# A change to a kernel

A Trainium2 kernel in raw Bass. Each change is traced through the code before it is run; then its result is given, and at the end why.

## The inputs

From the reference program:

~~~python
kernel_name = 'mk_xattn_ffn_d1_seqx_r8_75fbd6'
~~~

The reference program's inputs, by name, type and shape:

~~~text
x: float32 [2, 512, 128]
ctx_1024: float32 [2, 154, 128]
L0_xattn_ln_m_g: float32 [128]
L0_xattn_ln_m_b: float32 [128]
L0_xattn_ln_l_g: float32 [128]
L0_xattn_ln_l_b: float32 [128]
L0_xattn_Wq: float32 [128, 1024]
L0_xattn_Wkv: float32 [128, 2048]
L0_xattn_Wout: float32 [1024, 128]
L0_ffn_Wg: float32 [128, 8]
L0_ffn_W1: float32 [8, 128, 256]
L0_ffn_b1: float32 [8, 256]
L0_ffn_W2: float32 [8, 256, 128]
L0_ffn_b2: float32 [8, 128]
~~~

## The kernel

This version passes the check below. Parts that the changes do not touch are left out, as marked.

~~~python
from contextlib import ExitStack
import concourse.bass as bass
from concourse import mybir
F32 = mybir.dt.float32
F32R = mybir.dt.float32r
ALU = mybir.AluOpType
ACT = mybir.ActivationFunctionType
AX = mybir.AxisListType
P = 128
B, N, D = 2, 512, 128
M = 154
H, HD = 16, 64
PAIRS = H // 2
STEPS = PAIRS * B
J = N + M
JP = J + 2
JH = J // 2
QT = N // P
KT = 6
KP = J // KT
TILES = 2 * QT
CT = 2
CP = M // CT
E, HID, TOPK = 8, 256, 2
HC = HID // P
EPS = 1e-5
SCALE = HD ** -0.5
TURN_A = {n: 2 * n - 3 for n in range(2, TILES)}
PVS = {n: n - 4 for n in range(4, TILES)}
PVS_LATE = {0: KT - 2, 1: KT - 1}
UNITS = {0: "Q", 2: "K0", 4: "K1", 6: "V0", 7: "V1"}
TURN_B = {n: 2 * n - 2 for n in range(1, TILES - 1)}
O_COPY = 2
SPLIT_V = 7
SPLIT_QK = 6
RING = 6
def unit_of(beat, last):
    kind = UNITS.get(beat)
    return None if last and kind and kind[0] in "QK" else kind
def xattn_moe(nc, x, ctx_in, g_m, b_m, g_l, b_l, wq, wkv, wout, wg, w1, b1, w2, b2, out):
    with ExitStack() as stack:
        def sb(name, shape, dt=F32):
            return stack.enter_context(nc.sbuf_tensor(name, shape, dt))
        def ps(name, shape):
            return stack.enter_context(nc.psum_tensor(name, shape, F32))
        def sem(name):
            return stack.enter_context(nc.semaphore(name))
        x_tok = sb("x_tok", [P, B, QT, D])
        ctx_tok = sb("ctx_tok", [CP, B, CT, D])
        rows = sb("rows", [E * HC + 4, P])
        cols = sb("cols", [P, E * HC + 4])
        ident = sb("ident", [P, P])
# ... lines 53 to 55 left out
        moments = sb("moments", [P, B, QT + CT, 2])
        var_eps = sb("var_eps", [P, B, QT + CT])
        rstd = sb("rstd", [P, B, QT + CT])
        normed = sb("normed", [P, B, QT + CT, D])
        kv_t = sb("kv_t", [P, B, JP])
        kv_hi = sb("kv_hi", [P, B, JP], F32R)
        kv_lo = sb("kv_lo", [P, B, JP], F32R)
        wqk_raw = sb("wqk_raw", [P, 2, P])
        wqk_hi = sb("wqk_hi", [P, 2, P], F32R)
        wqk_lo = sb("wqk_lo", [P, 2, P], F32R)
        wv_raw = sb("wv_raw", [P, P])
        wv_hi = sb("wv_hi", [P, P], F32R)
        wv_lo = sb("wv_lo", [P, P], F32R)
        q_st = sb("q_st", [P, B, 2, 2, N], F32R)
        k_pair = sb("k_pair", [P, 2, JP], F32R)
        k_st = sb("k_st", [P, B, 2, JP], F32R)
# ... lines 72 to 78 left out
        wout_sb = sb("wout_sb", [P, PAIRS, D])
        w1_sb = sb("w1_sb", [P, E, HID])
        w1_hi = sb("w1_hi", [P, E, HID], F32R)
        w1_lo = sb("w1_lo", [P, E, HID], F32R)
        w2_sb = sb("w2_sb", [P, E * HC, D])
        wg_sb = sb("wg_sb", [P, E])
        b2_sb = sb("b2_sb", [E, D])
# ... lines 86 to 100 left out
        slots = ps("slots", [P, 2, 2, N])
        turned = ps("turned", [P, 2, N])
        proj = ps("proj", [P, N])
        o_ps = ps("o_ps", [P, N])
        hid_ps = slots[:, :, :, :].rearrange("p a b n -> p (a b) n")
        x_in = [sem(f"x_in{b}") for b in range(B)]
        ctx_loaded = sem("ctx_loaded")
        rows_loaded = sem("rows_loaded")
        wqk_loaded = sem("wqk_loaded")
        wv_loaded = sem("wv_loaded")
        w1_loaded = sem("w1_loaded")
        tail_loaded = sem("tail_loaded")
        consts = sem("consts")
        cols_turned = sem("cols_turned")
        cols_ready = sem("cols_ready")
        setup_p = sem("setup_p")
        setup_v = sem("setup_v")
        var_ready = sem("var_ready")
        rstd_ready = sem("rstd_ready")
        normed_ready = sem("normed_ready")
        norm_turned = sem("norm_turned")
        kv_ready = sem("kv_ready")
        kv_hi_ready = sem("kv_hi_ready")
        kv_lo_ready = sem("kv_lo_ready")
        wqk_hi_ready = sem("wqk_hi_ready")
        wqk_split = sem("wqk_split")
        wv_hi_ready = sem("wv_hi_ready")
        wv_split = sem("wv_split")
# ... lines 129 to 135 left out
        prob_done = sem("prob_done")
        q_hi_done = sem("q_hi_done")
        q_lo_done = sem("q_lo_done")
        q_doubled = sem("q_doubled")
        k_hi_done = sem("k_hi_done")
        k_lo_done = sem("k_lo_done")
        k_stacked = sem("k_stacked")
        v_copied = sem("v_copied")
        turn_ready = sem("turn_ready")
        even_copied = sem("even_copied")
# ... lines 146 to 171 left out
        wq_pair = wq.rearrange("d (r c) -> d r c", c=P)
        wkv_pair = wkv.rearrange("d (r c) -> d r c", c=P)
        def in_step(run):
            def for_engine(eng):
                for b in range(B):
                    run(0, b, b, b, False)
                with eng.Fori(1, PAIRS - 1) as pair:
                    for b in range(B):
                        run(pair, b, 2 * pair + b, B, False)
                for b in range(B):
                    run(PAIRS - 1, b, 2 * (PAIRS - 1) + b, B, b == B - 1)
            return for_engine
        @block.sync
        def _(sp):
            for b in range(B):
                sp.dma_start(x_tok[:, b], x[b].rearrange("(t p) d -> p t d", p=P)).then_inc(x_in[b], 16)
                if b == 0:
                    sp.dma_start(ctx_tok[:, :, :, :].rearrange("p b t d -> p (b t) d"),
                                 ctx_in.rearrange("b (t p) d -> p (b t) d", p=CP)).then_inc(ctx_loaded, 16)
            sp.dma_start(wv_raw[:, :], wkv_pair[:, PAIRS]).then_inc(wv_loaded, 16)
            def load_qk(pair):
                sp.wait_ge(wqk_split, pair)
                sp.dma_start(wqk_raw[:, 0], wq_pair[:, bass.ds(pair, 1)]).then_inc(wqk_loaded, 16)
                sp.dma_start(wqk_raw[:, 1], wkv_pair[:, bass.ds(pair, 1)]).then_inc(wqk_loaded, 16)
            def load_v(pair):
                sp.wait_ge(wv_split, pair)
                sp.dma_start(wv_raw[:, :], wkv_pair[:, bass.ds(pair + PAIRS, 1)]).then_inc(wv_loaded, 16)
            def spread(b, step):
                sp.wait_ge(q_lo_done, 2 * (step + 1))
                for h in range(2):
                    own, other = slice(h * HD, (h + 1) * HD), slice((1 - h) * HD, (2 - h) * HD)
                    sp.dma_start(q_st[other, b, h].bitcast(F32), q_st[own, b, h].bitcast(F32)) \
                      .then_inc(q_doubled, 16)
                sp.wait_ge(k_lo_done, 2 * (step + 1))
                for h in range(2):
                    for part in range(2):
                        sp.dma_start(k_st[part * HD:(part + 1) * HD, b, h, :].bitcast(F32),
                                     k_pair[h * HD:(h + 1) * HD, part, :].bitcast(F32)).then_inc(k_stacked, 16)
            spread(0, 0)
            load_qk(1)
            spread(1, 1)
            load_v(1)
            with sp.Fori(1, PAIRS - 1) as pair:
                spread(0, 2 * pair)
                load_qk(pair + 1)
                spread(1, 2 * pair + 1)
                load_v(pair + 1)
            spread(0, STEPS - 2)
            spread(1, STEPS - 1)
            for b in range(B):
                sp.wait_ge(acc_v, QT * E * (b + 1))
                sp.dma_start(out[b].rearrange("(t p) d -> p t d", p=P), acc[:, b]).then_inc(stored, 16)
            sp.wait_ge(stored, 16 * B)
        @block.tensor
        def _(pe):
            def three(out_ap, st_hi, st_lo, mv_hi, mv_lo):
                pe.matmul(out_ap, st_hi, mv_hi, start=True, stop=False)
                pe.matmul(out_ap, st_hi, mv_lo, start=False, stop=False)
                return pe.matmul(out_ap, st_lo, mv_hi, start=False, stop=True)
            def scores(b, step, n, first):
                h, t, slot = n // QT, n % QT, n % 2
                if n < 2:
                    if first:
                        pe.wait_ge(exp_done, TILES * (step - 1) + n + 7)
                else:
                    pe.wait_ge(exp_done, TILES * step + n - 1)
                if n == 0:
                    pe.wait_ge(q_doubled, 32 * (step + 1))
                    pe.wait_ge(k_stacked, 64 * (step + 1))
                for part in range(2):
                    for half in range(2):
                        mm = pe.matmul(slots[:, slot, half, 0:JH + 1], q_st[:, b, h, part, t * P:(t + 1) * P],
                                       k_st[:, b, h, half * JH:half * JH + JH + 1],
                                       start=(part == 0), stop=(part == 1))
                mm.then_inc(scores_ready, 1)
            def project_q(b):
                three(proj[:, :], wqk_hi[:, 0, :], wqk_lo[:, 0, :], kv_hi[:, b, 0:N], kv_lo[:, b, 0:N]) \
                    .then_inc(q_ready, 1)
            def project_k(b, half):
                at = slice(half * JP // 2, (half + 1) * JP // 2)
                three(proj[:, 0:JP // 2], wqk_hi[:, 1, :], wqk_lo[:, 1, :], kv_hi[:, b, at], kv_lo[:, b, at]) \
                    .then_inc(k_ready, 1)
            def project_v(b, half):
                for k in range(KT // 2):
                    kt = half * KT // 2 + k
                    at = slice(kt * KP, (kt + 1) * KP)
                    mm = three(proj[0:KP, k * P:(k + 1) * P], kv_hi[:, b, at], kv_lo[:, b, at],
                               wv_hi[:, :], wv_lo[:, :])
                mm.then_inc(v_ready, 1)
            def project(pair, b, step, first, last, kind):
                if kind == "Q":
                    if first == 0 and b == 0:
                        pe.wait_ge(k_lo_done, 2)
                        pe.wait_ge(kv_lo_ready, 2)
                    else:
                        pe.wait_ge(v_copied, 2 * step)
                    pe.wait_ge(wqk_split, pair + b + 1)
                    project_q(1 - b)
                elif kind == "K0":
                    pe.wait_ge(q_lo_done, 2 * (step + 2))
                    project_k(1 - b, 0)
                elif kind == "K1":
                    pe.wait_ge(k_lo_done, 2 * (step + 2) - 1)
                    project_k(1 - b, 1)
                elif kind == "V0":
                    if last:
                        pe.wait_ge(v_copied, 2 * step)
                    else:
                        pe.wait_ge(k_lo_done, 2 * (step + 2))
                    pe.wait_ge(wv_split, pair + 1)
                    project_v(b, 0)
                else:
                    pe.wait_ge(v_copied, 2 * step + 1)
                    project_v(b, 1)
            def turn(b, of, i, no_earlier=False):
                kt, h = i // 2, i % 2
                if i < 2:
                    pe.wait_ge(prob_done, TILES * of + QT * (h + 1))
                g = i - 2
                if g >= 0 or not no_earlier:
                    pe.wait_ge(even_copied if g % 2 == 0 else odd_copied, 6 * of + g // 2 + 1)
                for t in range(QT):
                    mm = pe.transpose(turned[0:KP, i % 2, t * P:(t + 1) * P],
                                      probs[:, b, h * QT + t, kt * KP:(kt + 1) * KP], ident[:, :])
                mm.then_inc(turn_ready, 1)
            def pv(b, of, kt, no_earlier=False):
                if kt == 0:
                    pe.wait_ge(v_copied, 2 * (of + 1))
# ... lines 300 to 303 left out
                for h in range(2):
                    mm = pe.matmul(o_ps[h * HD:(h + 1) * HD, :], v_sb[0:KP, b, kt, h * HD:(h + 1) * HD],
                                   ring[0:KP, (2 * kt + h) % RING, :], start=(kt == 0), stop=(kt == KT - 1))
                mm.then_inc(pv_done, 1)
            pe.wait_ge(consts, 1)
            pe.wait_ge(rows_loaded, 16 * 5)
            pe.transpose(o_ps[:, 0:E * HC + 4], rows[:, :], ident[0:E * HC + 4, 0:E * HC + 4]) \
              .then_inc(cols_turned, 1)
            for b in range(B):
                pe.wait_ge(normed_ready, (QT + CT) * (b + 1))
                if b == 1:
                    pe.wait_ge(kv_ready, 3)
                for t in range(QT):
                    pe.transpose(turned[:, 0, t * P:(t + 1) * P], normed[:, b, t, :], ident[:, :])
                for t in range(CT):
                    mm = pe.transpose(turned[:, 1, t * CP:(t + 1) * CP], normed[0:CP, b, QT + t, :],
                                      ident[0:CP, 0:CP])
                mm.then_inc(norm_turned, 1)
                if b == 0:
                    pe.wait_ge(kv_lo_ready, 1)
                    pe.wait_ge(wqk_split, 1)
                    project_q(0)
                    pe.wait_ge(q_lo_done, 2)
                    project_k(0, 0)
                    pe.wait_ge(k_lo_done, 1)
                    project_k(0, 1)
            pe.wait_ge(kv_ready, 5)
            def run(pair, b, step, first, last):
                for n in range(TILES):
                    scores(b, step, n, first)
                    if first >= 1 and n in TURN_A:
                        turn(1 - b, step - 1, TURN_A[n], no_earlier=(first == 1))
                    if n in PVS_LATE and first >= 2:
                        pv(b, step - 2, PVS_LATE[n])
                    if first >= 1 and n in PVS:
                        pv(1 - b, step - 1, PVS[n], no_earlier=(first == 1))
                    if unit_of(n, last):
                        project(pair, b, step, first, last, unit_of(n, last))
                    if first >= 1 and n in TURN_B:
                        turn(1 - b, step - 1, TURN_B[n], no_earlier=(first == 1))
            in_step(run)(pe)
            def out_project(b, bank):
                for t in range(QT):
                    for r in range(PAIRS):
                        mm = pe.matmul(bank[:, t * P:(t + 1) * P], o_t[:, b, r, t * P:(t + 1) * P],
                                       wout_sb[:, r, :], start=(r == 0), stop=(r == PAIRS - 1))
                mm.then_inc(out_proj, 1)
            def turn_x2(b):
                pe.wait_ge(normed_ready, B * (QT + CT) + QT * (b + 1))
                if b:
                    pe.wait_ge(acc_ready, 1)
                for t in range(QT):
                    mm = pe.transpose(proj[:, t * P:(t + 1) * P], normed[:, b, t, :], ident[:, :])
                mm.then_inc(x2_turned, 1)
            def logits(b):
                pe.wait_ge(x2_copied, b + 1)
                pe.wait_ge(o_copied, STEPS) if b == 0 else pe.wait_ge(score_copied, 1)
                for t in range(QT):
                    mm = pe.matmul(o_ps[:, t * E:(t + 1) * E], kv_t[:, b, t * P:(t + 1) * P], wg_sb[:, :],
                                   start=True, stop=True)
                mm.then_inc(logits_ready, 1)
            def bias_term(b):
                pe.wait_ge(score_ready, b + 1)
                for t in range(QT):
                    mm = pe.transpose(o_ps[0:E, t * P:(t + 1) * P], score[:, b, t, :], ident[:, :])
                mm.then_inc(score_turned, 1)
                pe.wait_ge(score_copied, b + 1)
                pe.wait_ge(x2_lo, b + 1)
                for t in range(QT):
                    mm = pe.matmul(proj[:, t * P:(t + 1) * P], score_t[:, b, t * P:(t + 1) * P],
                                   b2_sb[:, :], start=True, stop=True)
                mm.then_inc(bias_ready, 1)
            def hidden(g):
                b, e = g // E, g % E
# ... lines 378 to 388 left out
            def expert_out(g):
                e = g % E
                if g >= 2:
                    pe.wait_ge(acc_v, QT * (g - 1))
                elif g == 0:
                    pe.wait_ge(odd_copied, 6 * STEPS)
                pe.wait_ge(relu_done, HC * (g + 1))
                for t in range(QT):
                    for c in range(HC):
                        mm = pe.matmul(turned[:, g % 2, t * P:(t + 1) * P],
                                       ring[:, (g * HC + c) % RING, t * P:(t + 1) * P],
                                       w2_sb[:, e * HC + c, :], start=(c == 0), stop=(c == HC - 1))
                mm.then_inc(y_ready, 1)
# ... lines 402 to 426 left out
            expert_out(B * E - 1)
        @block.scalar
        def _(act):
            act.dma_start(rows[0:E * HC, :], b1.rearrange("e (c p) -> (e c) p", p=P)).then_inc(rows_loaded, 16)
            for n, v in enumerate([g_l, b_l, g_m, b_m]):
                act.dma_start(rows[E * HC + n:E * HC + n + 1, :], v.rearrange("(a d) -> a d", a=1)) \
                   .then_inc(rows_loaded, 16)
            act.dma_start(wqk_raw[:, 0], wq_pair[:, 0]).then_inc(wqk_loaded, 16)
            act.dma_start(wqk_raw[:, 1], wkv_pair[:, 0]).then_inc(wqk_loaded, 16)
            act.dma_start(w1_sb[:, :, :], w1.rearrange("e d h -> d e h")).then_inc(w1_loaded, 16)
            act.dma_start(wout_sb[:, :, :], wout.rearrange("(r p) d -> p r d", p=P)).then_inc(tail_loaded, 16)
            act.dma_start(w2_sb[:, :, :], w2.rearrange("e (c p) d -> p (e c) d", p=P)).then_inc(tail_loaded, 16)
            act.dma_start(wg_sb[:, :], wg).then_inc(tail_loaded, 16)
            act.dma_start(b2_sb[:, :], b2).then_inc(tail_loaded, 16)
            def split_qk(n):
                act.wait_ge(wqk_loaded, 32 * (n + 1))
                act.copy(wqk_hi[:, :, :], wqk_raw[:, :, :]).then_inc(wqk_hi_ready, 1)
            def split_v(n):
                act.wait_ge(wv_loaded, 16 * (n + 1))
                act.copy(wv_hi[:, :], wv_raw[:, :]).then_inc(wv_hi_ready, 1)
            def q_high(b, step):
                act.wait_ge(q_ready, step + 1)
                for h in range(2):
                    own = slice(h * HD, (h + 1) * HD)
                    act.activation(q_st[own, b, h, 0, :], proj[own, :], ACT.Copy, scale=SCALE) \
                       .then_inc(q_hi_done, 1)
            def k_high(step, half, none_before=False):
                act.wait_ge(k_ready, 2 * step + half + 1)
                if half == 0 and not none_before:
                    act.wait_ge(k_stacked, 64 * step)
                at = slice(half * JP // 2, (half + 1) * JP // 2)
                act.copy(k_pair[:, 0, at], proj[:, 0:JP // 2]).then_inc(k_hi_done, 1)
            def copy_v(b, step, half):
                act.wait_ge(v_ready, 2 * step + half + 1)
                kts = slice(half * KT // 2, (half + 1) * KT // 2)
                act.copy(v_sb[0:KP, b, kts].rearrange("p k c -> p (k c)"), proj[0:KP, 0:KT // 2 * P]) \
                   .then_inc(v_copied, 1)
            def copy_turned(of, i, no_earlier):
                act.wait_ge(turn_ready, 2 * KT * of + i + 1)
                if not (no_earlier and i < RING):
                    act.wait_ge(pv_done, KT * of + (i - RING) // 2 + 1)
                act.copy(ring[0:KP, i % RING, :], turned[0:KP, i % 2, :]).then_inc(even_copied, 1)
            act.wait_ge(cols_turned, 1)
            act.copy(cols[:, :], o_ps[:, 0:E * HC + 4]).then_inc(cols_ready, 1)
            split_qk(0)
            split_v(0)
            act.wait_ge(kv_ready, 3)
            act.copy(kv_hi[:, 0, :], kv_t[:, 0, :]).then_inc(kv_hi_ready, 1)
            q_high(0, 0)
            k_high(0, 0, none_before=True)
            k_high(0, 1)
            act.wait_ge(kv_ready, 5)
            act.copy(kv_hi[:, 1, :], kv_t[:, 1, :]).then_inc(kv_hi_ready, 1)
            def run(pair, b, step, first, last):
                for n in range(TILES):
                    kind = unit_of(n, last)
                    act.wait_ge(max_done, TILES * step + n + 1)
                    act.activation(probs[:, b, n, :].rearrange("p (a n) -> p a n", a=2),
                                   slots[:, n % 2, :, 0:JH], ACT.Exp, bias=neg_max[:, b, n:n + 1],
                                   accum_out=sums[:, b, n:n + 1]).then_inc(exp_done, 1)
                    if kind == "Q":
                        q_high(1 - b, step + 1)
                    elif kind and kind[0] == "K":
                        k_high(step + 1, int(kind[1]))
                    elif kind:
                        copy_v(b, step, int(kind[1]))
                    if first >= 1 and n in TURN_B:
                        copy_turned(step - 1, TURN_B[n], first == 1)
                    if b == 1 and n == SPLIT_V and not last:
                        act.wait_ge(v_ready, 2 * (step + 1))
                        split_v(pair + 1)
                    if b == 0 and n == SPLIT_QK and not (first == B and isinstance(pair, int)):
                        act.wait_ge(k_ready, 2 * (step + 2))
                        split_qk(pair + 1)
# ... lines 501 to 503 left out
            def gate_exp_of(b):
                act.wait_ge(gate_sub, b + 1)
                act.activation(g_exp[:, b], g_sub[:, b], ACT.Exp).then_inc(gate_exp, 1)
            def copy_x2(b):
                act.wait_ge(x2_turned, b + 1)
                act.copy(kv_t[:, b, 0:N], proj[:, :]).then_inc(x2_copied, 1)
                act.copy(kv_hi[:, b, 0:N], proj[:, :]).then_inc(x2_hi, 1)
            def relu(n):
                act.wait_ge(hid_ready, n + 1)
                if n >= RING:
                    act.wait_ge(y_ready, (n - RING) // HC + 1)
                act.activation(ring[:, n % RING, :], hid_ps[:, n % 4, :], ACT.Relu,
                               bias=cols[:, n % (E * HC):n % (E * HC) + 1]).then_inc(relu_done, 1)
            def copy_scores(b):
                act.wait_ge(score_turned, b + 1)
                act.copy(score_t[:, b, :], o_ps[0:E, :]).then_inc(score_copied, 1)
# ... lines 520 to 532 left out
        def _(dve):
            own = [0]
            def chained(op):
                op.then_inc(setup_v, 1)
                own[0] += 1
                dve.wait_ge(setup_v, own[0])
            def moments_of(b, tiles):
                for n, tile in tiles:
                    ins = dve.bn_stats(stats[0:tile.shape[0], b, n, :], tile)
                chained(ins)
                for n, tile in tiles:
                    ins = dve.bn_aggr(moments[0:tile.shape[0], b, n, :], stats[0:tile.shape[0], b, n, :])
                chained(ins)
            def apply_norm(b, tiles):
                for n, tile in tiles:
                    r = tile.shape[0]
                    dve.tensor_scalar(normed[0:r, b, n, :], tile, moments[0:r, b, n, 0:1],
                                      rstd[0:r, b, n:n + 1], ALU.subtract, ALU.mult).then_inc(normed_ready, 1)
            def q_low(b, step):
                for h in range(2):
                    own = slice(h * HD, (h + 1) * HD)
                    dve.wait_ge(q_hi_done, 2 * step + h + 1)
                    dve.scalar_tensor_tensor(q_st[own, b, h, 1, :], proj[own, :], SCALE,
                                             q_st[own, b, h, 0, :].bitcast(F32), ALU.mult, ALU.subtract) \
                       .then_inc(q_lo_done, 1)
            def k_low(step, half, none_before=False):
                dve.wait_ge(k_hi_done, 2 * step + half + 1)
                if half == 0 and not none_before:
                    dve.wait_ge(k_stacked, 64 * step)
                at = slice(half * JP // 2, (half + 1) * JP // 2)
                dve.tensor_tensor(k_pair[:, 1, at], proj[:, 0:JP // 2], k_pair[:, 0, at].bitcast(F32),
                                  ALU.subtract).then_inc(k_lo_done, 1)
            chained(dve.memset(moments[:, :, :, :], 1.0))
            dve.memset(kv_t[:, :, J:JP], 0.0).then_inc(kv_ready, 1)
            for b in range(B):
                if b == 0:
                    pass
                dve.wait_ge(x_in[b], 16)
                dve.wait_ge(ctx_loaded, 16)
                tiles = [(t, x_tok[:, b, t, :]) for t in range(QT)] + \
                        [(QT + t, ctx_tok[:, b, t, :]) for t in range(CT)]
                moments_of(b, tiles)
                dve.tensor_scalar(var_eps[:, b, 0:QT], moments[:, b, 0:QT, 1], 1.0 + EPS, EPS * EPS,
                                  ALU.mult, ALU.add).then_inc(var_ready, 1)
                dve.tensor_scalar(var_eps[:, b, QT:QT + CT], moments[:, b, QT:QT + CT, 1], EPS, None,
                                  ALU.add).then_inc(var_ready, 1)
                if b == 0:
                    dve.wait_ge(wqk_hi_ready, 1)
                    dve.tensor_tensor(wqk_lo[:, :, :], wqk_raw[:, :, :], wqk_hi[:, :, :].bitcast(F32),
                                      ALU.subtract).then_inc(wqk_split, 1)
                    dve.wait_ge(wv_hi_ready, 1)
                    dve.tensor_tensor(wv_lo[:, :], wv_raw[:, :], wv_hi[:, :].bitcast(F32),
                                      ALU.subtract).then_inc(wv_split, 1)
                dve.wait_ge(rstd_ready, b + 1)
                apply_norm(b, tiles)
                dve.wait_ge(norm_turned, b + 1)
                if b == 0:
                    dve.wait_ge(cols_ready, 1)
                g = E * HC
                dve.tensor_scalar(kv_t[:, b, 0:N], turned[:, 0, :], cols[:, g:g + 1], cols[:, g + 1:g + 2],
                                  ALU.mult, ALU.add).then_inc(kv_ready, 1)
                dve.tensor_scalar(kv_t[:, b, N:J], turned[:, 1, 0:M], cols[:, g + 2:g + 3],
                                  cols[:, g + 3:g + 4], ALU.mult, ALU.add).then_inc(kv_ready, 1)
                dve.wait_ge(kv_hi_ready, b + 1)
                dve.tensor_tensor(kv_lo[:, b, :], kv_t[:, b, :], kv_hi[:, b, :].bitcast(F32), ALU.subtract) \
                   .then_inc(kv_lo_ready, 1)
                if b == 0:
                    q_low(0, 0)
                    k_low(0, 0, none_before=True)
                    k_low(0, 1)
            def copy_turned(of, i, no_earlier):
                dve.wait_ge(turn_ready, 2 * KT * of + i + 1)
                if not (no_earlier and i < RING):
                    dve.wait_ge(pv_done, KT * of + (i - RING) // 2 + 1)
                dve.tensor_copy(ring[0:KP, i % RING, :], turned[0:KP, i % 2, :]).then_inc(odd_copied, 1)
            def reciprocal(b, step, n):
                dve.wait_ge(exp_done, TILES * step + n + 1)
                dve.reciprocal(recips[:, b, n:n + 1], sums[:, b, n:n + 1]).then_inc(recip_done, 1)
            def copy_output(b, of, pair):
                dve.wait_ge(pv_done, KT * (of + 1))
                if isinstance(pair, int):
                    to = o_t[:, b, pair, :]
                else:
                    to = o_t[:, b, bass.ds(pair, 1), :].rearrange("p a n -> p (a n)")
                dve.tensor_copy(to, o_ps[:, :]).then_inc(o_copied, 1)
            def run(pair, b, step, first, last):
                for n in range(TILES):
                    kind = unit_of(n, last)
                    dve.wait_ge(scores_ready, TILES * step + n + 1)
                    dve.tensor_reduce(neg_max[:, b, n:n + 1], slots[:, n % 2, :, 0:JH], AX.XY, ALU.max,
                                      negate=True).then_inc(max_done, 1)
                    if first >= 1 and n in TURN_A:
                        copy_turned(step - 1, TURN_A[n], first == 1)
                    if n >= 1:
                        reciprocal(b, step, n - 1)
                    elif first >= 1:
                        reciprocal(1 - b, step - 1, TILES - 1)
                    before = unit_of(n - 1, last)
                    if before == "Q":
                        q_low(1 - b, step + 1)
                    elif before and before[0] == "K":
                        k_low(step + 1, int(before[1]))
                    if n == O_COPY and first >= 2:
                        copy_output(b, step - 2, pair - 1)
                    if b == 1 and n == SPLIT_V and not last:
                        dve.wait_ge(wv_hi_ready, pair + 2)
                        dve.tensor_tensor(wv_lo[:, :], wv_raw[:, :], wv_hi[:, :].bitcast(F32),
                                          ALU.subtract).then_inc(wv_split, 1)
                    if b == 0 and n == SPLIT_QK and not (first == B and isinstance(pair, int)):
                        dve.wait_ge(wqk_hi_ready, pair + 2)
                        dve.tensor_tensor(wqk_lo[:, :, :], wqk_raw[:, :, :], wqk_hi[:, :, :].bitcast(F32),
                                          ALU.subtract).then_inc(wqk_split, 1)
            in_step(run)(dve)
            reciprocal(1, STEPS - 1, TILES - 1)
            copy_output(0, STEPS - 2, PAIRS - 1)
            def x1_and_moments(b, bank):
                dve.wait_ge(out_proj, b + 1)
                dve.tensor_tensor(acc[:, b].rearrange("p t d -> p (t d)"), bank,
                                  x_tok[:, b].rearrange("p t d -> p (t d)"), ALU.add).then_inc(x1_ready, 1)
                dve.wait_ge(x1_ready, b + 1)
                moments_of(b, [(t, acc[:, b, t, :]) for t in range(QT)])
                dve.tensor_scalar(var_eps[:, b, 0:QT], moments[:, b, 0:QT, 1], EPS, None, ALU.add) \
                   .then_inc(var_ready, 1)
            def norm_x1(b):
                dve.wait_ge(rstd_ready, B + b + 1)
                apply_norm(b, [(t, acc[:, b, t, :]) for t in range(QT)])
            def split_x2(b):
                dve.wait_ge(x2_hi, b + 1)
                dve.tensor_tensor(kv_lo[:, b, 0:N], proj[:, :], kv_hi[:, b, 0:N].bitcast(F32),
                                  ALU.subtract).then_inc(x2_lo, 1)
            def gate_start(b):
                dve.wait_ge(logits_ready, b + 1)
                lg = o_ps[:, 0:QT * E].rearrange("p (t e) -> p t e", e=E)
                chained(dve.tensor_reduce(g_neg[:, b, :], lg, AX.X, ALU.max))
                dve.tensor_tensor(g_sub[:, b], lg, g_neg[:, b, :].unsqueeze(2).to_broadcast([P, QT, E]),
                                  ALU.subtract).then_inc(gate_sub, 1)
# ... lines 669 to 691 left out
            def add_bias(b):
                dve.wait_ge(bias_ready, b + 1)
                dve.tensor_tensor(acc[:, b].rearrange("p t d -> p (t d)"), proj[:, :],
                                  acc[:, b].rearrange("p t d -> p (t d)"), ALU.add).then_inc(acc_ready, 1)
                dve.wait_ge(acc_ready, b + 1)
# ... lines 697 to 727 left out
        def _(pool):
            ones = pool.memset(ident[:, :], 0.0)
            ones.then_inc(setup_p, 1)
            pool.memset(earlier[:, :, :], 1.0).then_inc(setup_p, 1)
            pool.memset(half_power[:, :], -0.5).then_inc(setup_p, 1)
            pool.wait_ge(setup_p, 3)
            pool.affine_select(out=ident[:, :], in_=ident[:, :], compare_op=ALU.not_equal, fill=1.0,
                               base=0, pattern=[[-1, P]], channel_multiplier=1).then_inc(consts, 1)
            pool.affine_select(out=earlier[:, :, :], in_=earlier[:, :, :], compare_op=ALU.is_ge, fill=0.0,
                               base=-1, pattern=[[1, E], [-1, E]], channel_multiplier=0).then_inc(consts, 1)
            for b in range(B):
                pool.wait_ge(var_ready, 2 * (b + 1))
                pool.tensor_tensor(rstd[:, b, :], var_eps[:, b, :], half_power[:, :], ALU.pow) \
                    .then_inc(rstd_ready, 1)
            def run(pair, b, step, first, last):
                for n in range(TILES):
                    pool.wait_ge(recip_done, TILES * step + n + 1)
                    pool.tensor_tensor(probs[:, b, n, :], probs[:, b, n, :],
                                       recips[:, b, n:n + 1].to_broadcast([P, J]), ALU.mult) \
                        .then_inc(prob_done, 1)
            in_step(run)(pool)
            def split_w1(e):
                pool.tensor_copy(w1_hi[:, e, :], w1_sb[:, e, :]).then_inc(w1_hi_ready, 1)
                pool.wait_ge(w1_hi_ready, e + 1)
                pool.tensor_tensor(w1_lo[:, e, :], w1_sb[:, e, :], w1_hi[:, e, :].bitcast(F32), ALU.subtract) \
                    .then_inc(w1_split, 1)
            def scale_of(b):
                pool.wait_ge(var_ready, 2 * B + b + 1)
                pool.tensor_tensor(rstd[:, b, 0:QT], var_eps[:, b, 0:QT], half_power[:, 0:QT], ALU.pow) \
                    .then_inc(rstd_ready, 1)
            pool.wait_ge(w1_loaded, 16)
            for e in range(5):
                split_w1(e)
            scale_of(0)
            for e in range(5, E):
                split_w1(e)
            scale_of(1)
_INS = ['x', 'ctx_1024', 'L0_xattn_ln_m_g', 'L0_xattn_ln_m_b', 'L0_xattn_ln_l_g', 'L0_xattn_ln_l_b',
        'L0_xattn_Wq', 'L0_xattn_Wkv', 'L0_xattn_Wout', 'L0_ffn_Wg', 'L0_ffn_W1', 'L0_ffn_b1',
        'L0_ffn_W2', 'L0_ffn_b2']
def kernel(**inputs):
# ... lines 769 to 774 left out
    for name in _INS:
        a = _np.ascontiguousarray(inputs[name])
        arrays[f"in_{name}"] = a
        args.append(nc.dram_tensor(f"in_{name}", a.shape, _mybir.dt.from_np(a.dtype), kind="ExternalInput").ap())
    out = nc.dram_tensor("out_0", (B, N, D), _mybir.dt.float32, kind="ExternalOutput").ap()
# ... lines 780 to 783 left out
~~~

## The check

Each version is built for the chip and then run in the instruction-level simulator with its race detector on. The run must end, and the outputs must be finite and agree with the reference within bounds. A version can fail by a data race, a semaphore race, a deadlock, NaN or inf, wrong values, a read of memory that it has not written, or a refusal by the build. The simulator fills memory that was never written with NaN and refuses most reads of bytes that still belong to an earlier tile.

## Change 1, to the kernel above

~~~diff
--- before.py
+++ after.py
@@ -102,6 +102,7 @@
         turned = ps("turned", [P, 2, N])
         proj = ps("proj", [P, N])
         o_ps = ps("o_ps", [P, N])
+        first_k = [slots[:, 0, half, :] for half in range(2)]
         hid_ps = slots[:, :, :, :].rearrange("p a b n -> p (a b) n")
         x_in = [sem(f"x_in{b}") for b in range(B)]
         ctx_loaded = sem("ctx_loaded")
@@ -118,6 +119,7 @@
         var_ready = sem("var_ready")
         rstd_ready = sem("rstd_ready")
         normed_ready = sem("normed_ready")
+        normed1_ready = sem("normed1_ready")
         norm_turned = sem("norm_turned")
         kv_ready = sem("kv_ready")
         kv_hi_ready = sem("kv_hi_ready")
@@ -136,10 +138,9 @@
         prob_done = sem("prob_done")
         q_hi_done = sem("q_hi_done")
         q_lo_done = sem("q_lo_done")
-        q_doubled = sem("q_doubled")
+        spread_done = [[sem(f"spread_done{b}{h}") for h in range(2)] for b in range(B)]
         k_hi_done = sem("k_hi_done")
         k_lo_done = sem("k_lo_done")
-        k_stacked = sem("k_stacked")
         v_copied = sem("v_copied")
         turn_ready = sem("turn_ready")
         even_copied = sem("even_copied")
@@ -188,6 +189,7 @@
                 if b == 0:
                     sp.dma_start(ctx_tok[:, :, :, :].rearrange("p b t d -> p (b t) d"),
                                  ctx_in.rearrange("b (t p) d -> p (b t) d", p=CP)).then_inc(ctx_loaded, 16)
+            sp.dma_start(rows[0:E * HC, :], b1.rearrange("e (c p) -> (e c) p", p=P)).then_inc(rows_loaded, 16)
             sp.dma_start(wv_raw[:, :], wkv_pair[:, PAIRS]).then_inc(wv_loaded, 16)
             def load_qk(pair):
                 sp.wait_ge(wqk_split, pair)
@@ -196,19 +198,31 @@
             def load_v(pair):
                 sp.wait_ge(wv_split, pair)
                 sp.dma_start(wv_raw[:, :], wkv_pair[:, bass.ds(pair + PAIRS, 1)]).then_inc(wv_loaded, 16)
+            def double_q(b, h, step):
+                sp.wait_ge(q_lo_done, 2 * step + h + 1)
+                own, other = slice(h * HD, (h + 1) * HD), slice((1 - h) * HD, (2 - h) * HD)
+                sp.dma_start(q_st[other, b, h].bitcast(F32), q_st[own, b, h].bitcast(F32)) \
+                  .then_inc(spread_done[b][h], 16)
+            def stack_k(b, h, step):
+                sp.wait_ge(k_lo_done, 2 * (step + 1))
+                for part in range(2):
+                    sp.dma_start(k_st[part * HD:(part + 1) * HD, b, h, :].bitcast(F32),
+                                 k_pair[h * HD:(h + 1) * HD, part, :].bitcast(F32)) \
+                      .then_inc(spread_done[b][h], 16)
             def spread(b, step):
-                sp.wait_ge(q_lo_done, 2 * (step + 1))
                 for h in range(2):
-                    own, other = slice(h * HD, (h + 1) * HD), slice((1 - h) * HD, (2 - h) * HD)
-                    sp.dma_start(q_st[other, b, h].bitcast(F32), q_st[own, b, h].bitcast(F32)) \
-                      .then_inc(q_doubled, 16)
-                sp.wait_ge(k_lo_done, 2 * (step + 1))
+                    double_q(b, h, step)
                 for h in range(2):
-                    for part in range(2):
-                        sp.dma_start(k_st[part * HD:(part + 1) * HD, b, h, :].bitcast(F32),
-                                     k_pair[h * HD:(h + 1) * HD, part, :].bitcast(F32)).then_inc(k_stacked, 16)
-            spread(0, 0)
+                    stack_k(b, h, step)
+            for h in range(2):
+                stack_k(0, h, 0)
+                double_q(0, h, 0)
             load_qk(1)
+            sp.dma_start(w1_sb[:, :, :], w1.rearrange("e d h -> d e h")).then_inc(w1_loaded, 16)
+            sp.dma_start(wout_sb[:, :, :], wout.rearrange("(r p) d -> p r d", p=P)).then_inc(tail_loaded, 16)
+            sp.dma_start(w2_sb[:, :, :], w2.rearrange("e (c p) d -> p (e c) d", p=P)).then_inc(tail_loaded, 16)
+            sp.dma_start(wg_sb[:, :], wg).then_inc(tail_loaded, 16)
+            sp.dma_start(b2_sb[:, :], b2).then_inc(tail_loaded, 16)
             spread(1, 1)
             load_v(1)
             with sp.Fori(1, PAIRS - 1) as pair:
@@ -228,16 +242,17 @@
                 pe.matmul(out_ap, st_hi, mv_hi, start=True, stop=False)
                 pe.matmul(out_ap, st_hi, mv_lo, start=False, stop=False)
                 return pe.matmul(out_ap, st_lo, mv_hi, start=False, stop=True)
-            def scores(b, step, n, first):
+            def scores(pair, b, step, n, first):
                 h, t, slot = n // QT, n % QT, n % 2
                 if n < 2:
                     if first:
                         pe.wait_ge(exp_done, TILES * (step - 1) + n + 7)
                 else:
                     pe.wait_ge(exp_done, TILES * step + n - 1)
-                if n == 0:
-                    pe.wait_ge(q_doubled, 32 * (step + 1))
-                    pe.wait_ge(k_stacked, 64 * (step + 1))
+                if n == 1 and not first:
+                    pe.wait_ge(kv_lo_ready, 2 * B)
+                if t == 0:
+                    pe.wait_ge(spread_done[b][h], 48 * (pair + 1))
                 for part in range(2):
                     for half in range(2):
                         mm = pe.matmul(slots[:, slot, half, 0:JH + 1], q_st[:, b, h, part, t * P:(t + 1) * P],
@@ -247,9 +262,9 @@
             def project_q(b):
                 three(proj[:, :], wqk_hi[:, 0, :], wqk_lo[:, 0, :], kv_hi[:, b, 0:N], kv_lo[:, b, 0:N]) \
                     .then_inc(q_ready, 1)
-            def project_k(b, half):
+            def project_k(b, half, bank=proj):
                 at = slice(half * JP // 2, (half + 1) * JP // 2)
-                three(proj[:, 0:JP // 2], wqk_hi[:, 1, :], wqk_lo[:, 1, :], kv_hi[:, b, at], kv_lo[:, b, at]) \
+                three(bank[:, 0:JP // 2], wqk_hi[:, 1, :], wqk_lo[:, 1, :], kv_hi[:, b, at], kv_lo[:, b, at]) \
                     .then_inc(k_ready, 1)
             def project_v(b, half):
                 for k in range(KT // 2):
@@ -261,8 +276,8 @@
             def project(pair, b, step, first, last, kind):
                 if kind == "Q":
                     if first == 0 and b == 0:
-                        pe.wait_ge(k_lo_done, 2)
-                        pe.wait_ge(kv_lo_ready, 2)
+                        pe.wait_ge(kv_lo_ready, 2 * B)
+                        pe.wait_ge(q_lo_done, 2)
                     else:
                         pe.wait_ge(v_copied, 2 * step)
                     pe.wait_ge(wqk_split, pair + b + 1)
@@ -309,28 +324,26 @@
             pe.wait_ge(rows_loaded, 16 * 5)
             pe.transpose(o_ps[:, 0:E * HC + 4], rows[:, :], ident[0:E * HC + 4, 0:E * HC + 4]) \
               .then_inc(cols_turned, 1)
-            for b in range(B):
-                pe.wait_ge(normed_ready, (QT + CT) * (b + 1))
-                if b == 1:
-                    pe.wait_ge(kv_ready, 3)
-                for t in range(QT):
-                    pe.transpose(turned[:, 0, t * P:(t + 1) * P], normed[:, b, t, :], ident[:, :])
+            def turn_inputs(b, bank):
+                for t in range(QT):
+                    pe.transpose(bank[:, 0, t * P:(t + 1) * P], normed[:, b, t, :], ident[:, :])
                 for t in range(CT):
-                    mm = pe.transpose(turned[:, 1, t * CP:(t + 1) * CP], normed[0:CP, b, QT + t, :],
+                    mm = pe.transpose(bank[:, 1, t * CP:(t + 1) * CP], normed[0:CP, b, QT + t, :],
                                       ident[0:CP, 0:CP])
                 mm.then_inc(norm_turned, 1)
-                if b == 0:
-                    pe.wait_ge(kv_lo_ready, 1)
-                    pe.wait_ge(wqk_split, 1)
-                    project_q(0)
-                    pe.wait_ge(q_lo_done, 2)
-                    project_k(0, 0)
-                    pe.wait_ge(k_lo_done, 1)
-                    project_k(0, 1)
-            pe.wait_ge(kv_ready, 5)
+            pe.wait_ge(normed_ready, QT + CT)
+            turn_inputs(0, turned)
+            pe.wait_ge(kv_lo_ready, 1)
+            pe.wait_ge(wqk_split, 1)
+            project_k(0, 0, first_k[0])
+            pe.wait_ge(kv_lo_ready, 2)
+            project_k(0, 1, first_k[1])
+            project_q(0)
+            pe.wait_ge(normed1_ready, QT + CT)
+            turn_inputs(1, slots[:, 1])
             def run(pair, b, step, first, last):
                 for n in range(TILES):
-                    scores(b, step, n, first)
+                    scores(pair, b, step, n, first)
                     if first >= 1 and n in TURN_A:
                         turn(1 - b, step - 1, TURN_A[n], no_earlier=(first == 1))
                     if n in PVS_LATE and first >= 2:
@@ -349,7 +362,7 @@
                                        wout_sb[:, r, :], start=(r == 0), stop=(r == PAIRS - 1))
                 mm.then_inc(out_proj, 1)
             def turn_x2(b):
-                pe.wait_ge(normed_ready, B * (QT + CT) + QT * (b + 1))
+                pe.wait_ge(normed_ready, QT + CT + QT * (b + 1))
                 if b:
                     pe.wait_ge(acc_ready, 1)
                 for t in range(QT):
@@ -427,17 +440,11 @@
             expert_out(B * E - 1)
         @block.scalar
         def _(act):
-            act.dma_start(rows[0:E * HC, :], b1.rearrange("e (c p) -> (e c) p", p=P)).then_inc(rows_loaded, 16)
+            act.dma_start(wqk_raw[:, 1], wkv_pair[:, 0]).then_inc(wqk_loaded, 16)
+            act.dma_start(wqk_raw[:, 0], wq_pair[:, 0]).then_inc(wqk_loaded, 16)
             for n, v in enumerate([g_l, b_l, g_m, b_m]):
                 act.dma_start(rows[E * HC + n:E * HC + n + 1, :], v.rearrange("(a d) -> a d", a=1)) \
                    .then_inc(rows_loaded, 16)
-            act.dma_start(wqk_raw[:, 0], wq_pair[:, 0]).then_inc(wqk_loaded, 16)
-            act.dma_start(wqk_raw[:, 1], wkv_pair[:, 0]).then_inc(wqk_loaded, 16)
-            act.dma_start(w1_sb[:, :, :], w1.rearrange("e d h -> d e h")).then_inc(w1_loaded, 16)
-            act.dma_start(wout_sb[:, :, :], wout.rearrange("(r p) d -> p r d", p=P)).then_inc(tail_loaded, 16)
-            act.dma_start(w2_sb[:, :, :], w2.rearrange("e (c p) d -> p (e c) d", p=P)).then_inc(tail_loaded, 16)
-            act.dma_start(wg_sb[:, :], wg).then_inc(tail_loaded, 16)
-            act.dma_start(b2_sb[:, :], b2).then_inc(tail_loaded, 16)
             def split_qk(n):
                 act.wait_ge(wqk_loaded, 32 * (n + 1))
                 act.copy(wqk_hi[:, :, :], wqk_raw[:, :, :]).then_inc(wqk_hi_ready, 1)
@@ -450,12 +457,14 @@
                     own = slice(h * HD, (h + 1) * HD)
                     act.activation(q_st[own, b, h, 0, :], proj[own, :], ACT.Copy, scale=SCALE) \
                        .then_inc(q_hi_done, 1)
-            def k_high(step, half, none_before=False):
+            def k_high(step, half, before=None, bank=proj):
                 act.wait_ge(k_ready, 2 * step + half + 1)
-                if half == 0 and not none_before:
-                    act.wait_ge(k_stacked, 64 * step)
+                if half == 0 and before:
+                    pair, b = before
+                    for h in range(2):
+                        act.wait_ge(spread_done[b][h], 48 * (pair + 1))
                 at = slice(half * JP // 2, (half + 1) * JP // 2)
-                act.copy(k_pair[:, 0, at], proj[:, 0:JP // 2]).then_inc(k_hi_done, 1)
+                act.copy(k_pair[:, 0, at], bank[:, 0:JP // 2]).then_inc(k_hi_done, 1)
             def copy_v(b, step, half):
                 act.wait_ge(v_ready, 2 * step + half + 1)
                 kts = slice(half * KT // 2, (half + 1) * KT // 2)
@@ -470,13 +479,15 @@
             act.copy(cols[:, :], o_ps[:, 0:E * HC + 4]).then_inc(cols_ready, 1)
             split_qk(0)
             split_v(0)
-            act.wait_ge(kv_ready, 3)
-            act.copy(kv_hi[:, 0, :], kv_t[:, 0, :]).then_inc(kv_hi_ready, 1)
+            def inputs_high(b):
+                for i, at in enumerate([slice(0, N), slice(N, JP)]):
+                    act.wait_ge(kv_ready, 2 * b + i + 2)
+                    act.copy(kv_hi[:, b, at], kv_t[:, b, at]).then_inc(kv_hi_ready, 1)
+            inputs_high(0)
+            k_high(0, 0, bank=first_k[0])
+            k_high(0, 1, bank=first_k[1])
             q_high(0, 0)
-            k_high(0, 0, none_before=True)
-            k_high(0, 1)
-            act.wait_ge(kv_ready, 5)
-            act.copy(kv_hi[:, 1, :], kv_t[:, 1, :]).then_inc(kv_hi_ready, 1)
+            inputs_high(1)
             def run(pair, b, step, first, last):
                 for n in range(TILES):
                     kind = unit_of(n, last)
@@ -487,7 +498,7 @@
                     if kind == "Q":
                         q_high(1 - b, step + 1)
                     elif kind and kind[0] == "K":
-                        k_high(step + 1, int(kind[1]))
+                        k_high(step + 1, int(kind[1]), before=(pair, b))
                     elif kind:
                         copy_v(b, step, int(kind[1]))
                     if first >= 1 and n in TURN_B:
@@ -555,51 +566,53 @@
                     dve.scalar_tensor_tensor(q_st[own, b, h, 1, :], proj[own, :], SCALE,
                                              q_st[own, b, h, 0, :].bitcast(F32), ALU.mult, ALU.subtract) \
                        .then_inc(q_lo_done, 1)
-            def k_low(step, half, none_before=False):
+            def k_low(step, half, before=None, bank=proj):
                 dve.wait_ge(k_hi_done, 2 * step + half + 1)
-                if half == 0 and not none_before:
-                    dve.wait_ge(k_stacked, 64 * step)
+                if half == 0 and before:
+                    pair, b = before
+                    for h in range(2):
+                        dve.wait_ge(spread_done[b][h], 48 * (pair + 1))
                 at = slice(half * JP // 2, (half + 1) * JP // 2)
-                dve.tensor_tensor(k_pair[:, 1, at], proj[:, 0:JP // 2], k_pair[:, 0, at].bitcast(F32),
+                dve.tensor_tensor(k_pair[:, 1, at], bank[:, 0:JP // 2], k_pair[:, 0, at].bitcast(F32),
                                   ALU.subtract).then_inc(k_lo_done, 1)
             chained(dve.memset(moments[:, :, :, :], 1.0))
             dve.memset(kv_t[:, :, J:JP], 0.0).then_inc(kv_ready, 1)
+            def input_tiles(b):
+                return [(t, x_tok[:, b, t, :]) for t in range(QT)] + \
+                       [(QT + t, ctx_tok[:, b, t, :]) for t in range(CT)]
             for b in range(B):
-                if b == 0:
-                    pass
                 dve.wait_ge(x_in[b], 16)
                 dve.wait_ge(ctx_loaded, 16)
-                tiles = [(t, x_tok[:, b, t, :]) for t in range(QT)] + \
-                        [(QT + t, ctx_tok[:, b, t, :]) for t in range(CT)]
-                moments_of(b, tiles)
+                moments_of(b, input_tiles(b))
                 dve.tensor_scalar(var_eps[:, b, 0:QT], moments[:, b, 0:QT, 1], 1.0 + EPS, EPS * EPS,
                                   ALU.mult, ALU.add).then_inc(var_ready, 1)
                 dve.tensor_scalar(var_eps[:, b, QT:QT + CT], moments[:, b, QT:QT + CT, 1], EPS, None,
                                   ALU.add).then_inc(var_ready, 1)
-                if b == 0:
-                    dve.wait_ge(wqk_hi_ready, 1)
-                    dve.tensor_tensor(wqk_lo[:, :, :], wqk_raw[:, :, :], wqk_hi[:, :, :].bitcast(F32),
-                                      ALU.subtract).then_inc(wqk_split, 1)
-                    dve.wait_ge(wv_hi_ready, 1)
-                    dve.tensor_tensor(wv_lo[:, :], wv_raw[:, :], wv_hi[:, :].bitcast(F32),
-                                      ALU.subtract).then_inc(wv_split, 1)
-                dve.wait_ge(rstd_ready, b + 1)
-                apply_norm(b, tiles)
+            dve.wait_ge(rstd_ready, 1)
+            apply_norm(0, input_tiles(0))
+            dve.wait_ge(wqk_hi_ready, 1)
+            dve.tensor_tensor(wqk_lo[:, :, :], wqk_raw[:, :, :], wqk_hi[:, :, :].bitcast(F32),
+                              ALU.subtract).then_inc(wqk_split, 1)
+            dve.wait_ge(wv_hi_ready, 1)
+            dve.tensor_tensor(wv_lo[:, :], wv_raw[:, :], wv_hi[:, :].bitcast(F32),
+                              ALU.subtract).then_inc(wv_split, 1)
+            def inputs_low(b, bank):
                 dve.wait_ge(norm_turned, b + 1)
-                if b == 0:
-                    dve.wait_ge(cols_ready, 1)
                 g = E * HC
-                dve.tensor_scalar(kv_t[:, b, 0:N], turned[:, 0, :], cols[:, g:g + 1], cols[:, g + 1:g + 2],
+                dve.tensor_scalar(kv_t[:, b, 0:N], bank[:, 0, :], cols[:, g:g + 1], cols[:, g + 1:g + 2],
                                   ALU.mult, ALU.add).then_inc(kv_ready, 1)
-                dve.tensor_scalar(kv_t[:, b, N:J], turned[:, 1, 0:M], cols[:, g + 2:g + 3],
+                dve.tensor_scalar(kv_t[:, b, N:J], bank[:, 1, 0:M], cols[:, g + 2:g + 3],
                                   cols[:, g + 3:g + 4], ALU.mult, ALU.add).then_inc(kv_ready, 1)
-                dve.wait_ge(kv_hi_ready, b + 1)
-                dve.tensor_tensor(kv_lo[:, b, :], kv_t[:, b, :], kv_hi[:, b, :].bitcast(F32), ALU.subtract) \
-                   .then_inc(kv_lo_ready, 1)
-                if b == 0:
-                    q_low(0, 0)
-                    k_low(0, 0, none_before=True)
-                    k_low(0, 1)
+                for i, at in enumerate([slice(0, N), slice(N, JP)]):
+                    dve.wait_ge(kv_hi_ready, 2 * b + i + 1)
+                    dve.tensor_tensor(kv_lo[:, b, at], kv_t[:, b, at], kv_hi[:, b, at].bitcast(F32),
+                                      ALU.subtract).then_inc(kv_lo_ready, 1)
+            dve.wait_ge(cols_ready, 1)
+            inputs_low(0, turned)
+            k_low(0, 0, bank=first_k[0])
+            k_low(0, 1, bank=first_k[1])
+            q_low(0, 0)
+            inputs_low(1, slots[:, 1])
             def copy_turned(of, i, no_earlier):
                 dve.wait_ge(turn_ready, 2 * KT * of + i + 1)
                 if not (no_earlier and i < RING):
@@ -631,7 +644,7 @@
                     if before == "Q":
                         q_low(1 - b, step + 1)
                     elif before and before[0] == "K":
-                        k_low(step + 1, int(before[1]))
+                        k_low(step + 1, int(before[1]), before=(pair, b))
                     if n == O_COPY and first >= 2:
                         copy_output(b, step - 2, pair - 1)
                     if b == 1 and n == SPLIT_V and not last:
@@ -739,6 +752,12 @@
                 pool.wait_ge(var_ready, 2 * (b + 1))
                 pool.tensor_tensor(rstd[:, b, :], var_eps[:, b, :], half_power[:, :], ALU.pow) \
                     .then_inc(rstd_ready, 1)
+            pool.wait_ge(rstd_ready, B)
+            for n in range(QT + CT):
+                tile = x_tok[:, 1, n, :] if n < QT else ctx_tok[:, 1, n - QT, :]
+                r = tile.shape[0]
+                pool.tensor_scalar(normed[0:r, 1, n, :], tile, moments[0:r, 1, n, 0:1],
+                                   rstd[0:r, 1, n:n + 1], ALU.subtract, ALU.mult).then_inc(normed1_ready, 1)
             def run(pair, b, step, first, last):
                 for n in range(TILES):
                     pool.wait_ge(recip_done, TILES * step + n + 1)
~~~

### Trace

1. Hunks in order.
- `first_k` views `slots[:, 0, half, :]`.
- New semaphore `normed1_ready`. `q_doubled` and `k_stacked` give way to `spread_done[b][h]`.
- SP: the `b1` load, `double_q`, `stack_k`, a preamble order of K before Q, and the w1, wout, w2, wg and b2 loads.
- PE: `scores` takes `pair`, waits per head, and waits `kv_lo_ready` at n=1. `project_k` takes a bank. The Q beat's waits change. The preamble is rebuilt with K in slot 0, Q in `proj`, and batch 1 transposed into `slots[:, 1]`. The `turn_x2` count changes.
- ACT: its DMAs move, `k_high` takes `before`/`bank`, and `kv_hi` is made in two pieces.
- DVE: `k_low` likewise, statistics for both batches first, `kv_lo` in two pieces, no norm of batch 1.
- Pool: norms batch 1.

2. Load counts. `rows_loaded` gets one `b1` load from SP and four from ACT, 80 in all, and PE waits `16 * 5`. `wqk_loaded` still gets 32 before `split_qk(0)`. `tail_loaded` keeps four DMAs and `w1_loaded` one. SP reaches its moved loads after `load_qk(1)`, whose wait is `wqk_split` ≥ 1. The `b1` load precedes every SP wait, so `cols_turned` depends on nothing later in SP's stream.

3. `spread_done[b][h]`: one step of batch b adds 16 from `double_q` and 32 from the two `stack_k` DMAs, 48 in all. First trip pair 0: wait 48. Middle pair 3: 192. Last pair 7: 384. Can a later DMA fill in for an unfinished one, as the Trainium skill's DMA page warns for two DMAs sharing a semaphore? The next increment on `[b][h]` is `double_q(b, h, step + 2)`, waiting `q_lo_done` ≥ 2·(step+2)+h+1. That Q is projected at beat 0 of step+1, behind PE's waits at n=0 and n=4 of step. ACT's and DVE's `k_high`/`k_low` waits sit in their own streams before their parts of that Q. Every wait is for the full total with nothing further in flight.

4. `double_q` for h=0 now goes at `q_lo_done` ≥ 2·step+1. It reads `q_st[0:64, b, 0]`, both parts. DVE's low part for h=0 is that increment, and DVE first waited `q_hi_done` for the high part. It writes `q_st[64:128, b, 0]`, while the h=1 producers write `q_st[64:128, b, 1]`, so the bytes are disjoint. PE's older scores on those bytes finished before `q_ready`, since matmuls complete in order per the Trainium skill's TensorE page.

5. `k_pair` reuse: `k_high(step + 1, 0, before=(pair, b))` waits both heads at 48·(pair+1), which covers all four stack DMAs of this step. DVE does the same, and half 1 follows half 0 on each queue. `k_st[b, h]` is rewritten only after `k_lo_done` of the new step, which follows PE's reads two steps earlier.

6. Statistics and norms. DVE makes `moments` and `var_eps` for b=0 (`var_ready` 2) and b=1 (4) with no wait on Pool between. Pool's pow for b=1 waits 4, so it also has batch 1's `moments`, `x_tok` and `ctx_tok`, which DVE awaited first. Pool waits `rstd_ready` ≥ 2 before its six `tensor_scalar`; the page's warning about Pool cores reading across instructions is met. Operands are all SBUF, 128 or 77 partitions, with fp32 `[r, 1]` scalars. PE waits `normed1_ready` ≥ 6, which is QT + CT. Later `normed_ready` is 6, then 10 and 14, matching `QT + CT + QT * (b + 1)`.

7. The halves of kv. `kv_ready`: memset 1, batch 0 at 2 and 3, batch 1 at 4 and 5. `inputs_high` waits 2, 3 and 4, 5. `kv_hi_ready` runs 1 to 4 and DVE waits exactly those. `JP` is 668, so K half 0 reads columns 0:334, inside the first piece 0:512 (`kv_lo_ready` ≥ 1). Half 1 reads 334:668 and needs both pieces; PE waits 2. The pad columns 666:668 come from the memset and are within `slice(N, JP)`.

8. Does the preamble stall? ACT goes cols, splits, `kv_hi` 0, K0, K1, Q, `kv_hi` 1. DVE goes norm 0, wqk and wv splits, kv 0, K0, K1, Q, kv 1. PE goes cols, transposes 0, K0, K1, Q, transposes 1, and scores after. SP waits `k_lo_done` 2, then `q_lo_done` 1 and 2. The orders agree, and Pool needs only `var_ready` 4, emitted before DVE's first `rstd_ready` wait. No cycle appears.

9. PSUM banks in the preamble. K halves occupy two banks of slot 0, Q is in `proj`, batch 1 in the two banks of slot 1. ACT reads `first_k[0]` after `k_ready` 1 while PE writes another bank; DVE reads it after `k_hi_done` 1 while ACT reads the other bank. On `proj`, DVE's h=0 read touches partitions 0:64 and ACT's h=1 touches 64:128, distinct quadrants.

10. Does the first score overwrite K in slot 0? `scores(..., n=0)` waits `spread_done[0][0]` ≥ 48, and those stack DMAs waited `k_lo_done` 2, after both engines read both banks. Does n=1 overwrite the batch 1 transposes? `if n == 1 and not first` waits `kv_lo_ready` ≥ 4, after DVE's reads of `slots[:, 1]`. `first` is 0 only at step 0, and step 1 has its exp wait.

11. The Q beat of step 0 waits `kv_lo_ready` 4 and `q_lo_done` 2. `proj` last held Q of step 0, read by ACT and DVE before that count; K was never in `proj` there, so dropping `k_lo_done` 2 loses nothing. K0 waits `q_lo_done` 4 and K1 waits `k_lo_done` 3, both from the new step.

12. `turned` after the removed `kv_ready` waits: batch 0's reads end before `kv_lo_ready` 1, which PE awaited; the next writers are the `turn` calls of step 1. Batch 1 no longer uses it. Norm output `normed[:, 1]` is rewritten only in the tail, after `norm_turned` 2.

13. `hidden`, `add_expert` and parts of the tail are left out; no printed name they would need was removed apart from the two replaced semaphores, which the printed lines account for.

14. Weighing: no fault follows from the printed lines. The riskiest new access is PE writing scores into `slots[:, 1]` after the batch 1 transposes, closed by `pe.wait_ge(kv_lo_ready, 2 * B)`; next is slot 0 after K, closed by the 48-count wait. The forecast is a pass, the residual risk lying in Pool's new `tensor_scalar` with two pointer scalars.

Verdict before the run: it passes the check (chance of passing: 87 in 100).

### Result

The version passed the check.

## Why change 1 passed

A near version failed with a semaphore race:

~~~text
SemaphoreRace: Activation (I-1746) waits for semaphore $136 spread_done1 >= 48, which can be met by SP (I-63) (incremented it to 16), SP (I-64) (incremented it to 32), SP (I-66) (incremented it to 48) and also by SP (I-64) (incremented it to 32), SP (I-66) (incremented it to 48), SP (I-78) (incremented it to 64): on hardware the wait may pass after either.
~~~

From that version to this one (the hunks that bear on the fault; 2 others are left out):

~~~diff
--- before.py
+++ after.py
@@ -139,5 +139,5 @@
         q_hi_done = sem("q_hi_done")
         q_lo_done = sem("q_lo_done")
-        spread_done = [sem(f"spread_done{h}") for h in range(2)]
+        spread_done = [[sem(f"spread_done{b}{h}") for h in range(2)] for b in range(B)]
         k_hi_done = sem("k_hi_done")
         k_lo_done = sem("k_lo_done")
@@ -203,10 +203,11 @@
                 own, other = slice(h * HD, (h + 1) * HD), slice((1 - h) * HD, (2 - h) * HD)
                 sp.dma_start(q_st[other, b, h].bitcast(F32), q_st[own, b, h].bitcast(F32)) \
-                  .then_inc(spread_done[h], 16)
+                  .then_inc(spread_done[b][h], 16)
             def stack_k(b, h, step):
                 sp.wait_ge(k_lo_done, 2 * (step + 1))
                 for part in range(2):
                     sp.dma_start(k_st[part * HD:(part + 1) * HD, b, h, :].bitcast(F32),
-                                 k_pair[h * HD:(h + 1) * HD, part, :].bitcast(F32)).then_inc(spread_done[h], 16)
+                                 k_pair[h * HD:(h + 1) * HD, part, :].bitcast(F32)) \
+                      .then_inc(spread_done[b][h], 16)
             def spread(b, step):
                 for h in range(2):
@@ -242,5 +243,5 @@
                 pe.matmul(out_ap, st_hi, mv_lo, start=False, stop=False)
                 return pe.matmul(out_ap, st_lo, mv_hi, start=False, stop=True)
-            def scores(b, step, n, first):
+            def scores(pair, b, step, n, first):
                 h, t, slot = n // QT, n % QT, n % 2
                 if n < 2:
@@ -252,5 +253,5 @@
                     pe.wait_ge(kv_lo_ready, 2 * B)
                 if t == 0:
-                    pe.wait_ge(spread_done[h], 48 * (step + 1))
+                    pe.wait_ge(spread_done[b][h], 48 * (pair + 1))
                 for part in range(2):
                     for half in range(2):
@@ -343,5 +344,5 @@
             def run(pair, b, step, first, last):
                 for n in range(TILES):
-                    scores(b, step, n, first)
+                    scores(pair, b, step, n, first)
                     if first >= 1 and n in TURN_A:
                         turn(1 - b, step - 1, TURN_A[n], no_earlier=(first == 1))
@@ -457,9 +458,10 @@
                     act.activation(q_st[own, b, h, 0, :], proj[own, :], ACT.Copy, scale=SCALE) \
                        .then_inc(q_hi_done, 1)
-            def k_high(step, half, none_before=False, bank=proj):
+            def k_high(step, half, before=None, bank=proj):
                 act.wait_ge(k_ready, 2 * step + half + 1)
-                if half == 0 and not none_before:
+                if half == 0 and before:
+                    pair, b = before
                     for h in range(2):
-                        act.wait_ge(spread_done[h], 48 * step)
+                        act.wait_ge(spread_done[b][h], 48 * (pair + 1))
                 at = slice(half * JP // 2, (half + 1) * JP // 2)
                 act.copy(k_pair[:, 0, at], bank[:, 0:JP // 2]).then_inc(k_hi_done, 1)
@@ -497,5 +499,5 @@
                         q_high(1 - b, step + 1)
                     elif kind and kind[0] == "K":
-                        k_high(step + 1, int(kind[1]))
+                        k_high(step + 1, int(kind[1]), before=(pair, b))
                     elif kind:
                         copy_v(b, step, int(kind[1]))
@@ -565,9 +567,10 @@
                                              q_st[own, b, h, 0, :].bitcast(F32), ALU.mult, ALU.subtract) \
                        .then_inc(q_lo_done, 1)
-            def k_low(step, half, none_before=False, bank=proj):
+            def k_low(step, half, before=None, bank=proj):
                 dve.wait_ge(k_hi_done, 2 * step + half + 1)
-                if half == 0 and not none_before:
+                if half == 0 and before:
+                    pair, b = before
                     for h in range(2):
-                        dve.wait_ge(spread_done[h], 48 * step)
+                        dve.wait_ge(spread_done[b][h], 48 * (pair + 1))
                 at = slice(half * JP // 2, (half + 1) * JP // 2)
                 dve.tensor_tensor(k_pair[:, 1, at], bank[:, 0:JP // 2], k_pair[:, 0, at].bitcast(F32),
@@ -642,5 +645,5 @@
                         q_low(1 - b, step + 1)
                     elif before and before[0] == "K":
-                        k_low(step + 1, int(before[1]))
+                        k_low(step + 1, int(before[1]), before=(pair, b))
                     if n == O_COPY and first >= 2:
                         copy_output(b, step - 2, pair - 1)
~~~

The easiest place to break was the count on the joint Q and K semaphore. In the near version both batches incremented `spread_done[h]`. The message lets `spread_done1 >= 48` be met by SP I-63, I-64 and I-66, or by I-64, I-66 and I-78. The first three are likely head 1's two `stack_k` DMAs and its `double_q` at step 0, and I-78 likely `double_q(1, 1, 1)`. Step 1's Q is projected at beat 0 of step 0. PE has by then waited only for head 0; its head 1 wait comes at n=4 and Activation's at beat 2. Nothing therefore held I-78 behind I-63, and the wait could pass with a step 0 transfer unfinished.

`.then_inc(spread_done[b][h], 16)` with `48 * (pair + 1)` prevents this. The next increment of `[0][1]` is `double_q(0, 1, 2)`, gated by `q_lo_done` at 6. That Q is projected at beat 0 of step 1, after the step 0 waits in the PE, Activation and DVE streams. The rule is in the message (a wait must not be satisfiable by different increments) and in the Trainium skill's DMA page, which warns about two DMAs in flight on one semaphore. The pass itself shows nothing about the chip.

The trace in hindsight. The forecast was right. Step 3 decided it: it counted 16 + 32 = 48 per step of a batch, found the next increment at `step + 2`, and placed that Q behind the waits of all three consuming engines. That is the very property the near version lacked. Step 13 rested on left-out lines. The result settles, for the simulator, the doubt in step 14 about Pool's `tensor_scalar` with two pointer scalars, and agrees with the closings of slot 0 and slot 1 in step 10.

To carry over. When separate DMA semaphores are merged into one counter, find the next increment after each full total and check that it is ordered behind every engine's wait for that total, or behind the increments that make up the total; here two consecutive steps could not share head 1's counter, but steps two apart could.
